# A change to a kernel

A Trainium2 kernel in raw Bass. Each change is traced through the code before it is run; then its result is given, and at the end why.

## The inputs

From the reference program:

~~~python
kernel_name = 'mk_decoder_preln_d4_seqx_r4_42b31f'
~~~

The reference program's inputs, by name, type and shape:

~~~text
x: float32 [8, 256, 256]
ctx_1024: float32 [8, 256, 256]
L0_attn_Wq: float32 [16, 16]
L0_attn_Wk: float32 [16, 16]
L0_attn_Wv: float32 [16, 16]
L0_xattn_Wq: float32 [256, 256]
L0_xattn_bq: float32 [256]
L0_xattn_Wk: float32 [256, 256]
L0_xattn_bk: float32 [256]
L0_xattn_Wv: float32 [256, 256]
L0_xattn_bv: float32 [256]
L0_xattn_Wo: float32 [256, 256]
L0_xattn_bo: float32 [256]
L0_ffn_w_router: float32 [8, 256]
L0_ffn_w_gate: float32 [8, 704, 256]
L0_ffn_w_up: float32 [8, 704, 256]
L0_ffn_w_down: float32 [8, 256, 704]
L1_attn_decay_logit: float32 [256]
L1_attn_W: float32 [256, 256]
L1_attn_b: float32 [256]
L1_attn_conv_w: float32 [256, 1, 5]
L1_attn_conv_b: float32 [256]
L1_xattn_Wq: float32 [16, 256, 16]
L1_xattn_Wk: float32 [16, 256, 16]
L1_xattn_Wv: float32 [16, 256, 16]
L1_xattn_Wo: float32 [256, 256]
L1_xattn_bo: float32 [256]
L1_ffn_w_router: float32 [256]
L1_ffn_W_qkv: float32 [768, 256]
L1_ffn_W_out: float32 [256, 256]
L1_ffn_g1: float32 [256]
L1_ffn_g2: float32 [256]
L1_ffn_W1: float32 [682, 256]
L1_ffn_W2: float32 [682, 256]
L1_ffn_W3: float32 [256, 682]
L2_attn_w_fc: float32 [256, 256]
L2_attn_w_proj: float32 [256, 256]
L2_attn_ln_g: float32 [256]
L2_attn_ln_b: float32 [256]
L2_xattn_wq: float32 [256, 1024]
L2_xattn_wk: float32 [256, 1024]
L2_xattn_wv: float32 [256, 1024]
L2_xattn_wo: float32 [1024, 256]
L2_xattn_bo: float32 [256]
L2_xattn_w1: float32 [256, 1024]
L2_xattn_b1: float32 [1024]
L2_xattn_w2: float32 [1024, 256]
L2_xattn_b2: float32 [256]
L2_xattn_ln1_g: float32 [256]
L2_xattn_ln1_b: float32 [256]
L2_xattn_ln2_g: float32 [256]
L2_xattn_ln2_b: float32 [256]
L2_ffn_Wg: float32 [8, 256]
L2_ffn_W1: float32 [8, 256, 1024]
L2_ffn_b1: float32 [8, 1024]
L2_ffn_W2: float32 [8, 1024, 256]
L2_ffn_b2: float32 [8, 256]
L3_attn_W_attn: float32 [256, 768]
L3_attn_b_attn: float32 [768]
L3_attn_W_proj: float32 [256, 256]
L3_attn_b_proj: float32 [256]
L3_attn_rel_pos_emb: float32 [16, 256, 16]
L3_xattn_weight: float32 [256, 128]
L3_xattn_kp_w: float32 [256, 256]
L3_xattn_kp_b: float32 [256]
L3_ffn_k0: bool [512, 1024]
L3_ffn_k1: bool [1024, 1024]
L3_ffn_k2: bool [1024, 256]
L3_ffn_s0: float32 []
L3_ffn_s1: float32 []
L3_ffn_s2: float32 []
~~~

## The kernel

This version passes the check below. Parts that the changes do not touch are left out, as marked.

~~~python
import itertools
from contextlib import ExitStack
import numpy as np
import concourse.bass as bass
from concourse import mybir
F32 = mybir.dt.float32
BF16 = mybir.dt.bfloat16
U8 = mybir.dt.uint8
I32 = mybir.dt.int32
U32 = mybir.dt.uint32
ALU = mybir.AluOpType
ACT = mybir.ActivationFunctionType
AX_X = mybir.AxisListType.X
P = 128
B, T, D = 8, 256, 256
TILES = B * T // P
DC = D // P
GROUPS = 4
# ... lines 19 to 21 left out
SLAB = 4096
ARENA = 9 * SLAB - 1024
# ... lines 24 to 30 left out
        self.k, self.name, self.engine, self.unit = k, name, engine, unit
        self.sem = k.ctx.enter_context(k.nc.semaphore(name))
        self.reserved = self.raised = 0
    def reserve(self, n):
        events = Events(self, self.reserved, n)
        self.reserved += n
        return events
class Events:
    def __init__(self, signal, base, n):
        self.counter, self.base, self.n = signal, base, n
# ... lines 41 to 43 left out
    def up(self):
        s = self.counter
        assert self.base <= s.raised < self.base + self.n, (s.name, s.raised, self.base, self.n)
        s.raised += 1
        s.k.last[s.engine] = (self, s.raised - self.base)
        return s.sem
# ... lines 50 to 52 left out
    def wait_ge(self, events, i=None):
        value = events.value(events.n if i is None else i)
        if value > self.seen.get(events.counter.name, 0):
            self.eng.wait_ge(events.counter.sem, value)
            self.seen[events.counter.name] = value
# ... lines 58 to 62 left out
class Uses:
    def __init__(self, k, first=0, count=8):
        self.k, self.first, self.count, self.at = k, first, count, 0
        self.table, self.counts = [], {"dve": 0, "act": 0, "sums": 0}
    def add(self, engine, banks=1, at=None):
        if at is None:
            if self.at % self.count + banks > self.count:
                self.at += self.count - self.at % self.count
            at = self.first + self.at % self.count
            self.at += banks
        self.counts[engine] += 1
        self.table.append((at, banks, engine, self.counts[engine]))
        return len(self.table) - 1
    def close(self):
        self.fill = self.k.counter("psum_filled", "pe").reserve(len(self.table))
        self.empty = {e: self.k.counter("emptied_by_" + e, e).reserve(self.counts[e]) for e in ("dve", "act")}
        self.empty["sums"] = self.k.counter("sums_divided", "dve").reserve(self.counts["sums"])
        return self
    def bank(self, u):
        at, banks = self.table[u][0:2]
        return self.k.psum[:, 512 * at:512 * (at + banks)]
    def take(self, u):
        at, banks = self.table[u][0:2]
        for j in range(at, at + banks):
            if self.k.emptied[j]:
                self.k.pe.wait_ge(*self.k.emptied[j])
            self.k.emptied[j] = self.emptied(u)
        return self.bank(u)
    def fills(self, u):
        assert self.fill.counter.raised == self.fill.base + u, (u, self.fill.counter.raised - self.fill.base)
        return self.fill.up()
    def filled(self, u):
        return self.fill, u + 1
    def empties(self, u):
        e, n = self.table[u][2:]
        assert self.empty[e].counter.raised == self.empty[e].base + n - 1, (u, e, n)
        return self.empty[e].up()
# ... lines 100 to 102 left out
    def by(self, u, engine):
        return self.table[u][2] == engine
class Core:
    def __init__(self, nc, d, ctx):
        self.nc, self.d, self.ctx = nc, d, ctx
        self.signals, self.last, self.emptied = {}, {}, [None] * 8
        self.pe, self.dve, self.act, self.pool, self.sp = (
            Queue(eng, self.counter(name + "_step", name)) for name, eng in
            (("pe", nc.tensor), ("dve", nc.vector), ("act", nc.scalar), ("pool", nc.gpsimd), ("sp", nc.sync)))
# ... lines 112 to 116 left out
        self.zT = sb("zT", [P, DC, TILES * P])
        arena = sb("arena", [P, ARENA])
        self.arena = arena[:, :]
# ... lines 120 to 150 left out
    def counter(self, name, engine, unit=1):
        if name not in self.signals:
            self.signals[name] = Signal(self, name, engine, unit)
        return self.signals[name]
    def loads(self, name, n):
        return self.counter(name, "dma", 16).reserve(n)
# ... lines 157 to 159 left out
        for mark in marks:
# ... lines 161 to 167 left out
def copied(k, engine, out, in_, scale=None, bias=None):
    nc = k.nc
    if engine == "act":
        if scale is None and bias is None:
            return nc.scalar.copy(out, in_)
        return nc.scalar.activation(out, in_, ACT.Identity, bias=0.0 if bias is None else bias,
                                    scale=1.0 if scale is None else scale)
    if scale is None and bias is None:
        return nc.vector.tensor_copy(out, in_)
    if bias is None:
        return nc.vector.tensor_scalar(out, in_, scale, None, ALU.mult)
    if scale is None:
        return nc.vector.tensor_scalar(out, in_, bias, None, ALU.add)
    return nc.vector.tensor_scalar(out, in_, scale, bias, ALU.mult, ALU.add)
# ... lines 182 to 201 left out
        k, nc, at = self.k, self.k.nc, slice(4 * g, 4 * g + 4)
# ... lines 203 to 208 left out
class Norm:
# ... lines 210 to 215 left out
        self.turned = k.counter("z_turned", "pe").reserve(DC * groups)
        self.zT = [k.counter("zT_by_" + e, e).reserve(groups) for e in ("dve", "act")]
# ... lines 218 to 222 left out
        self.done = {"z": 0, "z_act": 0, "twice": 0, "pe": GROUPS - groups, "dve": GROUPS - groups, "act": GROUPS - groups}
    def next(self, what, last):
        n = self.done[what]
        self.done[what] = max(n, last + 1)
# ... lines 227 to 233 left out
        for mark in x_in:
# ... lines 235 to 238 left out
    def dve_z(self, last):
# ... lines 240 to 243 left out
    def act_z(self, last):
# ... lines 245 to 250 left out
    def dve_zT(self, last):
# ... lines 252 to 254 left out
    def copy_turned(self, g, c):
        k = self.k
        q, engine = ((k.dve, "dve"), (k.act, "act"))[c]
        if self.gain:
            q.wait_ge(self.gain_in)
        q.wait_ge(self.turned, DC * g + c + 1)
        copied(k, engine, k.zT[:, c, 512 * g:512 * g + 512], k.psum[:, 512 * (6 + c):512 * (7 + c)],
               self.gain[0][:, c:c + 1] if self.gain else None,
               self.gain[1][:, c:c + 1] if self.gain else None).then_inc(self.zT[c].up(), 1)
    def pool_final(self, g):
        k, nc, at = self.k, self.k.nc, slice(4 * g, 4 * g + 4)
# ... lines 266 to 278 left out
    def act_twice(self, last):
        k = self.k
        self.act_z(last)
        if self.gain:
            for g in self.next("twice", last):
                if g >= 2:
                    self.act_zT(g - 2)
                    k.act.wait_ge(self.turned, DC * (g - 1))
# ... lines 287 to 293 left out
    def act_zT(self, last):
# ... lines 295 to 299 left out
    def pe_zT(self, last):
        k, nc = self.k, self.k.nc
        for g in self.next("pe", last):
# ... lines 303 to 307 left out
            for c in range(DC):
# ... lines 309 to 315 left out
                t.then_inc(self.turned.up(), 1)
# ... lines 317 to 321 left out
class StoreResult:
    def __init__(self, k):
        self.k, self.stored = k, k.loads("out_stored", GROUPS)
# ... lines 325 to 329 left out
    def sp_final(self, g, *x_in):
        k = self.k
        for mark in x_in:
            k.sp.wait_ge(*mark)
        k.nc.sync.dma_start(k.d["out"].rearrange("(i p) c -> p i c", p=P)[:, 4 * g:4 * g + 4, :],
                            k.x[:, 4 * g:4 * g + 4, :]).then_inc(self.stored.up(), 16)
        if g == GROUPS - 1:
            k.sp.wait_ge(self.stored)
class Bias:
    def __init__(self, k, norm, row):
        self.k, self.norm, self.row = k, norm, row
# ... lines 341 to 343 left out
        for mark in row_in + tuple(self.norm.z_in(TILES - 1)):
# ... lines 345 to 348 left out
class Product:
    def __init__(self, k, uses, norm, srcT, w, bias):
        self.k, self.uses, self.norm, self.srcT, self.w, self.bias = k, uses, norm, srcT, w, bias
        self.pairs = [uses.add("dve") for _ in range(TILES // 2)]
    def x_in(self, g):
        return self.uses.emptied(self.pairs[2 * g + 1])
    def pe(self, ready):
        k, nc, chunks = self.k, self.k.nc, self.w.shape[1]
        for n, u in enumerate(self.pairs):
            for mark in ready(2 * n):
                k.pe.wait_ge(*mark)
            bank = self.uses.take(u)
            for j in range(2):
                i = 2 * n + j
                pairs = [(self.srcT[:, c, P * i:P * i + P], self.w[:, c, :]) for c in range(chunks)]
                mm = products(nc, bank[:, D * j:D * j + D], pairs)
            mm.then_inc(self.uses.fills(u), 1)
            if n % 2:
                self.norm.pe_final(n // 2)
# ... lines 368 to 383 left out
class Features:
    def __init__(self, k, uses, dst, wT, src, groups=GROUPS, bias=None):
        self.k, self.uses, self.dst, self.wT, self.src, self.groups, self.bias = k, uses, dst, wT, src, groups, bias
        self.use = []
        for _ in range(groups):
            self.add(("dve", "act"))
    def add(self, engines):
        self.use.append([self.uses.add(engines[m % 2]) for m in range(DC)])
    def done(self, g):
        return [self.uses.emptied(u) for u in self.use[g]]
    def pe(self, g, ready):
        k = self.k
        for mark in ready:
            k.pe.wait_ge(*mark)
        for m, u in enumerate(self.use[g]):
            products(k.nc, self.uses.take(u), [(self.wT[:, c, P * m:P * m + P], self.src[:, c, 512 * g:512 * g + 512])
                                               for c in range(self.src.shape[1])]).then_inc(self.uses.fills(u), 1)
    def empty(self, g, engine):
        k = self.k
        q = k.dve if engine == "dve" else k.act
        for m, u in enumerate(self.use[g]):
            if self.uses.by(u, engine):
                q.wait_ge(*self.uses.filled(u))
                copied(k, engine, self.dst[:, m, 512 * g:512 * g + 512], self.uses.bank(u),
                       bias=None if self.bias is None else self.bias[:, m:m + 1]).then_inc(self.uses.empties(u), 1)
# ... lines 409 to 412 left out
class Turn:
    def __init__(self, k, uses, src, dst, tiles, scale=None, bias=None):
        self.k, self.uses, self.src, self.dst, self.scale, self.bias = k, uses, src, dst, scale, bias
        self.use = []
        for _ in range(tiles // 4):
            self.add()
    def add(self):
        self.use.append([self.uses.add(("dve", "act")[c]) for c in range(DC)])
    def done(self, g):
        return [self.uses.emptied(u) for u in self.use[g]]
    def pe(self, g, *ready):
        k = self.k
        for mark in ready:
            k.pe.wait_ge(*mark)
        for c, u in enumerate(self.use[g]):
            bank = self.uses.take(u)
            for j in range(4):
                t = k.nc.tensor.transpose(bank[:, P * j:P * j + P], self.src[:, 4 * g + j, P * c:P * c + P], k.ident)
            t.then_inc(self.uses.fills(u), 1)
    def empty(self, g, engine, c):
        k = self.k
        q, u = (k.dve if engine == "dve" else k.act), self.use[g][c]
        q.wait_ge(*self.uses.filled(u))
        copied(k, engine, self.dst[:, c, 512 * g:512 * g + 512], self.uses.bank(u),
               None if self.scale is None else self.scale[:, c:c + 1],
               None if self.bias is None else self.bias[:, c:c + 1]).then_inc(self.uses.empties(u), 1)
# ... lines 439 to 466 left out
        for mark in ready(b):
            k.pe.wait_ge(*mark)
        bank = use.take(u)
# ... lines 470 to 475 left out
        for mark in ready(b):
            k.pe.wait_ge(*mark)
        bank = use.take(u)
# ... lines 479 to 482 left out
def spectra_out(k, engine, use, uses, dst, halves):
    q = k.dve if engine == "dve" else k.act
    for b, u in uses:
        if use.by(u, engine):
            q.wait_ge(*use.filled(u))
            copied(k, engine, dst[:, :, b, :], use.bank(u).rearrange("p (a n) -> p a n", a=halves)).then_inc(use.empties(u), 1)
class L0Context:
    def __init__(self, k, uses):
        self.k, self.uses, slab, d = k, uses, k.slab, k.d
# ... lines 492 to 505 left out
class L0Attention(Stage):
# ... lines 507 to 514 left out
        self.norm = Norm(k)
# ... lines 516 to 535 left out
        k, nc, pe, use = self.k, self.k.nc, self.k.pe, self.uses
# ... lines 537 to 568 left out
        k, act, use, context = self.k, self.k.act, self.uses, self.context
# ... lines 570 to 579 left out
    def dve(self):
        k, nc, dve, use = self.k, self.k.nc, self.k.dve, self.uses
# ... lines 582 to 592 left out
        for mark in self.norm.zT_in(GROUPS - 1):
            dve.wait_ge(*mark)
        nc.vector.reduce_sum(self.sumT.rearrange("p (c b) -> p c b", c=DC),
                             k.zT[:, :, :].rearrange("p c (b t) -> p c b t", b=B), AX_X).then_inc(self.summed.up(), 1)
# ... lines 597 to 627 left out
class L0Autocorrelation(Stage):
# ... lines 629 to 636 left out
        self.bq, self.bk, self.bv = (self.rows[:, D * n:D * n + D] for n in range(3))
        self.bo = slab[6][:, 2816:3072]
# ... lines 639 to 652 left out
        self.norm = Norm(k, turned=False)
        self.bias = Bias(k, self.norm, self.bo)
# ... lines 655 to 672 left out
        k, nc, pe, use = self.k, self.k.nc, self.k.pe, self.uses
# ... lines 674 to 681 left out
        bank, w = use.take(self.w_turn), k.small[:, 384 + 3 * T:384 + 4 * T]
# ... lines 683 to 686 left out
        bank = use.take(self.w_spec)
# ... lines 688 to 700 left out
        self.product.norm = self.next.norm
        self.product.pe(lambda i: [use.emptied(self.out[2 * (i // 4) + 1])])
    def act(self):
        k, nc, act, use = self.k, self.k.nc, self.k.act, self.uses
# ... lines 705 to 710 left out
        nc.scalar.activation(w, corr, ACT.Exp, bias=neg, scale=1.0 / HD).then_inc(self.exps.up(), 1)
# ... lines 712 to 729 left out
        nc, dve, at = self.k.nc, self.k.dve, slice(1024 * n, 1024 * n + 1024)
# ... lines 731 to 743 left out
    def dve(self):
        k, nc, dve, use = self.k, self.k.nc, self.k.dve, self.uses
# ... lines 746 to 751 left out
        cols = k.slab[6][:, 3200:3328]
# ... lines 753 to 770 left out
        for u, dst in ((self.w_turn, self.wT), (self.w_spec, self.wf)):
            dve.wait_ge(*use.filled(u))
            nc.vector.tensor_copy(dst, use.bank(u)[:, 0:256].rearrange("p (a r) -> p a r", a=2)).then_inc(use.empties(u), 1)
# ... lines 774 to 792 left out
        k, nc, pool, use = self.k, self.k.nc, self.k.pool, self.uses
# ... lines 794 to 814 left out
class Router:
    def __init__(self, k, uses, norm, fetched, tiles, capacity, renormalise):
        self.k, self.uses, self.norm, self.fetched = k, uses, norm, fetched
# ... lines 818 to 843 left out
    def pe(self):
        k, nc, pe, use = self.k, self.k.nc, self.k.pe, self.uses
        pe.wait_ge(self.fetched)
        bank = use.take(self.use_logits)
        for i in range(TILES):
            self.norm.pe_zT(i // 4)
            for mark in self.norm.zT_in(i // 4):
                pe.wait_ge(*mark)
            mm = products(nc, bank[:, E * i:E * i + E], [(k.zT[:, c, P * i:P * i + P], self.wr[:, c, :]) for c in range(DC)])
        mm.then_inc(use.fills(self.use_logits), 1)
        pe.wait_ge(self.chosen)
        bank, flat = use.take(self.use_counts), self.hot.rearrange("p k i e -> p (k i e)")
        nc.tensor.matmul(bank[:, 0:256], k.earlier, flat, start=True, stop=True)
        nc.tensor.matmul(bank[:, 256:512], k.all_ones, flat, start=True, stop=True).then_inc(use.fills(self.use_counts), 1)
        bank, N = use.take(self.use_rows), 2 * TILES
        for c in range(N):
            pe.wait_ge(self.one_hot, c // 8 + 1)
            mm = nc.tensor.matmul(bank[:, 0:2 * self.tiles], self.low[:, c, :], self.parts[:, c, :],
                                  start=(c == 0), stop=(c == N - 1))
        mm.then_inc(use.fills(self.use_rows), 1)
# ... lines 864 to 877 left out
        k, nc, dve, use = self.k, self.k.nc, self.k.dve, self.uses
# ... lines 879 to 888 left out
        per_tile, before, place = (scratch[:, 768 + 256 * n:1024 + 256 * n] for n in range(3))
        by_expert, bank = "p (e n) -> p e n", use.bank(self.use_counts)
# ... lines 891 to 936 left out
    def invert(self):
        k, nc, dve, use, tiles, N = self.k, self.k.nc, self.k.dve, self.uses, self.tiles, 2 * TILES
# ... lines 939 to 951 left out
        number, second, empty = (k.slab[8][:, 2624 + 48 * n:2624 + 48 * n + tiles] for n in range(3))
        bank = use.bank(self.use_rows)
# ... lines 954 to 961 left out
        nc.vector.tensor_tensor(self.choice, empty, number, ALU.add).then_inc(self.routed.up(), 1)
# ... lines 963 to 981 left out
class Mixture(Stage):
    def rows_shared(self, per, blocks, ring=2):
# ... lines 984 to 990 left out
        self.per = per
# ... lines 992 to 1014 left out
    def sp_combine(self, dram):
        k = self.k
        rows = dram.rearrange("(r i p) c -> p r i c", p=P, r=2)
        for stored in self.y_stored:
            k.sp.wait_ge(stored)
# ... lines 1020 to 1049 left out
        cols = self.cols = k.d["L0_ffn_w"].shape[2]
        I = self.I = next(n for n in range(cols) if 2 * DC * n + tiles_of(n) * D == cols)
# ... lines 1052 to 1055 left out
        self.up = [w[:, DC * I:2 * DC * I].rearrange("p (c i) -> p c i", c=DC) for w in self.wbuf]
        self.down = [w[:, 2 * DC * I:cols].rearrange("p (m n) -> p m n", m=MT) for w in self.wbuf]
        at = cols * self.RING
# ... lines 1059 to 1070 left out
        self.norm = Norm(k)
# ... lines 1072 to 1090 left out
        at = min(P * m, self.I - P)
        return slice(at, at + P)
    def pe_turn(self, j):
        k, nc, use = self.k, self.k.nc, self.uses
# ... lines 1095 to 1101 left out
        bank, at = self.uses.take(self.gu[j][n]), self.half * n
# ... lines 1103 to 1107 left out
        k, nc, use = self.k, self.k.nc, self.uses
# ... lines 1109 to 1116 left out
        k, nc, use = self.k, self.k.nc, self.uses
        for u in self.hid_use[j]:
            k.pe.wait_ge(*use.emptied(u))
        bank = use.take(self.y_use[j])
        products(nc, bank[:, 0:D], [(self.hidT[j % 2][:, m, :], self.down[j % self.RING][:, m, :]) for m in range(self.MT)]).then_inc(use.fills(self.y_use[j]), 1)
    def pe(self):
        pe, use = self.k.pe, self.uses
        self.router.pe()
        self.pe_turn(0)
        for j in range(BLOCKS + 1):
            if j < BLOCKS:
                pe.wait_ge(self.ring[j % self.RING], j // self.RING + 1)
                pe.wait_ge(*use.emptied(self.turn[j]))
                self.pe_half(j, 0)
            if j:
                self.pe_hidden(j - 1)
            if j < BLOCKS:
                self.pe_half(j, 1)
                self.pe_turn(j + 1)
            if j:
                self.pe_out(j - 1)
        self.finals("pe")
# ... lines 1139 to 1232 left out
class L1Context:
# ... lines 1234 to 1248 left out
    def done(self):
        return self.keys.done(GROUPS - 1) + self.pairs.done()
    def pool(self):
        self.k.nc.gpsimd.memset(self.values, 0.0).then_inc(self.cleared.up(), 1)
# ... lines 1253 to 1279 left out
    def pe(self):
        k, nc, pe, use = self.k, self.k.nc, self.k.pe, self.uses
        pe.wait_ge(self.fetch.loaded)
        self.norm.pe_zT(GROUPS - 1)
        for g in range(GROUPS):
            self.context.keys.pe(g, [(self.context.fetch.loaded,)])
        for n, u in enumerate(self.out):
            self.context.pairs.pe_pair(n)
            pe.wait_ge(self.state_in, n // 2 + 1)
            pe.wait_ge(self.conv_in, n // 2 + 1)
            if n >= TILES // 4:
                pe.wait_ge(self.pool_conv_in, n // 2 - GROUPS // 2 + 1)
            bank = use.take(u)
            for j in range(2):
                i, out = 2 * n + j, bank[:, D * j:D * j + D]
                for c in range(DC):
                    nc.tensor.matmul(out, self.state[:, c, P * i:P * i + P], self.w[:, c, :], start=(c == 0), stop=(c == DC - 1))
                for c in range(DC):
                    mm = nc.tensor.matmul(out[:, P * c:P * c + P], self.conv[:, c, P * i:P * i + P], k.ident,
                                          start=False, stop=True, skip_group_check=True)
            mm.then_inc(use.fills(u), 1)
            if n % 2:
                self.next.norm.pe_final(n // 2)
# ... lines 1303 to 1381 left out
class PairValues:
# ... lines 1383 to 1387 left out
    def add(self, engine):
        self.use.append(self.uses.add(engine))
    def done(self):
        return [self.uses.emptied(u) for u in self.use[-2:]]
    def pe(self, ready):
        for n in range(len(self.use)):
            for mark in ready(2 * n):
                self.k.pe.wait_ge(*mark)
            self.pe_pair(n)
    def pe_pair(self, n):
        k, u = self.k, self.use[n]
        bank = self.uses.take(u)
        for j in range(2):
            i = 2 * n + j
            pairs = [(self.src[:, c, P * i:P * i + P], self.w[:, c, :]) for c in range(DC)]
            mm = products(k.nc, bank[:, D * j:D * j + D], pairs)
        mm.then_inc(self.uses.fills(u), 1)
    def empty(self, engine, cleared):
        for n in range(len(self.use)):
            self.empty_pair(n, engine, cleared)
    def empty_pair(self, n, engine, cleared):
        k, u = self.k, self.use[n]
        q = k.dve if engine == "dve" else k.act
        if self.uses.by(u, engine):
            q.wait_ge(*cleared)
            q.wait_ge(*self.uses.filled(u))
            copied(k, engine, self.dst[:, 16 * n:16 * n + 16, 0:3:2, :],
                   self.uses.bank(u).rearrange("p (x n e) -> p x n e", n=2, e=HD)).then_inc(self.uses.empties(u), 1)
class Queries:
# ... lines 1417 to 1421 left out
    def add(self):
        self.use.append([self.uses.add(("dve", "act")[m % 2]) for m in range(DC)])
    def done(self, g):
        return [self.uses.emptied(u) for u in self.use[g]]
    def pe(self, g, ready):
        k = self.k
        for mark in ready:
            k.pe.wait_ge(*mark)
        for m, u in enumerate(self.use[g]):
            products(k.nc, self.uses.take(u), [(self.wT[:, c, P * m:P * m + P], self.src[:, c, 512 * g:512 * g + 512])
                                               for c in range(self.src.shape[1])]).then_inc(self.uses.fills(u), 1)
    def empty(self, g, engine):
        k = self.k
        q, m = (k.dve, 0) if engine == "dve" else (k.act, 1)
        u = self.use[g][m]
        q.wait_ge(*self.uses.filled(u))
        for p in range(2):
            last = copied(k, engine, self.dst[p][:, m, 512 * g:512 * g + 512], self.uses.bank(u), k.head_scale[:, p:p + 1],
                          None if self.bias is None else self.bias[:, 2 * p + m:2 * p + m + 1])
        last.then_inc(self.uses.empties(u), 1)
class Attention:
# ... lines 1443 to 1471 left out
    def done(self, n):
        return self.uses.emptied(self.at_sum[n])
# ... lines 1474 to 1477 left out
    def heads(self, h):
        n, t, keys, chunks = self.groups[h // 2]
# ... lines 1480 to 1484 left out
    def minus_top(self, h):
        per = 4 * len(self.groups[h // 2][3])
        return self.k.small[:, 1024 + 8 * (h % 4):1024 + 8 * (h % 4) + per]
    def pe_score(self, h):
        k, nc, use = self.k, self.k.nc, self.uses
        n, t, keys, chunks = self.groups[h // 2]
# ... lines 1491 to 1496 left out
        for head, s, p, c, at in self.heads(h):
            strip = slice(32 * s, 32 * s + 32)
# ... lines 1499 to 1515 left out
    def pe_total(self, g):
        k, nc, use = self.k, self.k.nc, self.uses
        n, t, keys, chunks = self.groups[g]
# ... lines 1519 to 1522 left out
        for c in chunks:
            for p in range(2):
                for a, kt in enumerate(keys):
                    for s in range(4):
                        turned, at = at_of[c, p, s]
# ... lines 1528 to 1536 left out
    def pe(self, before, between={}):
        for mark in before:
            self.k.pe.wait_ge(*mark)
        U = self.units
        for h in range(U + 4):
            if h in between:
                between[h]()
            if h < U:
                self.pe_score(h)
            if 2 <= h < U + 2:
                self.pe_turn(h - 2)
            if self.total_at(h) is not None:
                self.pe_total(self.total_at(h))
    def act_exp(self, h):
        k, nc, act, use = self.k, self.k.nc, self.k.act, self.uses
        n, t, keys, chunks = self.groups[h // 2]
# ... lines 1553 to 1588 left out
    def dve_turned(self, h):
# ... lines 1590 to 1592 left out
        for s, u in enumerate(self.at_turn[h]):
# ... lines 1594 to 1596 left out
            nc.vector.tensor_copy(self.turned[h % 4][:, 512 * s:512 * s + 512], use.bank(u)).then_inc(use.empties(u), 1)
        if h % 2 and self.last_of(g):
# ... lines 1599 to 1601 left out
            if n >= 2:
                dve.wait_ge(*self.done(n - 2))
# ... lines 1604 to 1624 left out
class L1Attention(Stage):
    def __init__(self, k):
# ... lines 1627 to 1634 left out
        scores, turned = ([s[n][:, 1024 * m:1024 * m + 1024] for m in range(4)] for n in (2, 3))
# ... lines 1636 to 1639 left out
    def pe(self):
        self.k.pe.wait_ge(self.fetch.loaded)
        for g in range(GROUPS):
            self.norm.pe_zT(g)
            self.queries.pe(g, self.norm.zT_in(g))
        self.attention.pe(self.before)
        self.product.norm = self.next.norm
        self.product.pe(lambda i: [self.attention.done(i // 4 * 4 + 3)])
# ... lines 1648 to 1662 left out
    def sp(self):
        self.k.sp.wait_ge(*self.attention.done(TILES - 1))
        self.next.fetch.sp()
class L1MixtureOfDepths(Stage):
    EPS = 1e-6
    def __init__(self, k):
# ... lines 1669 to 1720 left out
        scores, turned = ([a[:, 0:1024], a[:, 1024:2048], b[:, 0:1024], b[:, 1024:2048]] for a, b in
# ... lines 1722 to 1769 left out
    def pe_out(self, n):
        k, use, u = self.k, self.uses, self.out_use[n]
        k.pe.wait_ge(*self.attention.done(2 * n + 1))
# ... lines 1773 to 1983 left out
    def pool(self):
        k, nc, pool = self.k, self.k.nc, self.k.pool
        for n in range(6):
            nc.gpsimd.memset(self.values[:, 512 * n:512 * n + 512], 0.0).then_inc(self.cleared.up(), 1)
# ... lines 1988 to 1999 left out
class L2Attention(Stage):
# ... lines 2001 to 2030 left out
    def pe_score(self, v):
# ... lines 2032 to 2036 left out
        for j in range(self.MT // 2):
            m, us = self.MT // 2 * half + j, self.score_use[v][2 * j:2 * j + 2]
            banks = [use.take(u) for u in us]
# ... lines 2040 to 2064 left out
    def pe(self):
        self.k.pe.wait_ge(self.fetch.loaded)
        for v in range(len(self.units) + 1):
            if v < len(self.units):
                self.pe_score(v)
            if v:
                self.pe_total(v - 1)
# ... lines 2072 to 2122 left out
class L2Cosine(Stage):
    HEAD = 64
    def __init__(self, k):
# ... lines 2126 to 2160 left out
        def context():
            for _ in range(2):
                self.k_use.append(u.add("dve", 2))
                self.v_use.append(u.add("act", 2))
        def queries():
            self.q_use.extend(u.add("dve", 2) for _ in range(2))
        context()
        queries()
        self.again = Turn(k, u, k.z, k.zT, 0, scale=g2, bias=b2n)
        for b in range(B):
            self.kv_use.append([u.add("dve") for _ in range(MT // 4)])
            self.qT_use.append([u.add("act") for _ in range(MT // 2)])
            if b + 1 < B:
                context()
            self.oT_use.append([u.add("act") for _ in range(MT // 2)])
            if b + 1 < B:
                queries()
# ... lines 2178 to 2181 left out
        for g in range(GROUPS + 1):
            if g < GROUPS:
                if g == 1:
                    self.again.add()
                self.h_use.append([u.add("act") for _ in range(MT)])
            if g:
                self.out_use.append([u.add("dve") for _ in range(2)])
        u.close()
        self.ctx_normed = k.counter("ctx_normed", "dve").reserve(TILES)
        self.mlp_loaded = k.loads("mlp_weights_loaded", 2)
# ... lines 2192 to 2210 left out
    def pe_queries(self, b):
        for i in (2 * b, 2 * b + 1):
            self.pe_rows(self.q_use[i], self.wq, self.k.zT, i)
    def pe(self):
# ... lines 2215 to 2220 left out
        for mark in self.ctx_turn.done(GROUPS - 1) + self.norm.zT_in(GROUPS - 1):
# ... lines 2222 to 2265 left out
        for g in range(GROUPS + 1):
            if g < GROUPS:
                if g == 1:
                    self.again.pe(GROUPS - 1, (self.renormed, GROUPS))
                for mark in self.again.done(g):
                    pe.wait_ge(*mark)
                for m, u in enumerate(self.h_use[g]):
                    products(nc, use.take(u), [(self.w1[:, c, P * m:P * m + P], k.zT[:, c, 512 * g:512 * g + 512])
# ... lines 2274 to 2304 left out
    def act(self):
# ... lines 2306 to 2310 left out
        self.norm.act_zT(GROUPS - 1)
        for mark in self.ctx_turn.done(GROUPS - 1) + self.norm.zT_in(GROUPS - 1):
# ... lines 2313 to 2349 left out
    def dve_unit(self, r, dst, u, free):
# ... lines 2351 to 2359 left out
        nc.vector.tensor_tensor(dst.rearrange("p (h e) -> p h e", h=H), heads,
# ... lines 2361 to 2375 left out
    def dve(self):
# ... lines 2377 to 2388 left out
        self.norm.dve_zT(GROUPS - 1)
        for mark in self.ctx_turn.done(GROUPS - 1) + self.norm.zT_in(GROUPS - 1):
# ... lines 2391 to 2436 left out
    def pool(self):
# ... lines 2438 to 2445 left out
        self.pool_bias(k.z, self.bo, 0, self.z_biased)
        for b in range(B):
# ... lines 2448 to 2450 left out
            if b < GROUPS - 1:
                self.pool_bias(k.z, self.bo, b + 1, self.z_biased)
# ... lines 2453 to 2468 left out
class L2Mixture(Mixture):
    def __init__(self, k):
# ... lines 2471 to 2480 left out
        hid = k.arena[:, 4 * SLAB:4 * SLAB + 2 * 4352]
        self.hid = [hid[:, 4352 * n:4352 * n + MT * CAPACITY].rearrange("p (m t) -> p m t", m=MT) for n in range(2)]
        self.b1_flat, self.b1 = k.small[:, 0:E * MT], k.small[:, 0:E * MT].rearrange("p (e m) -> p e m", e=E)
        self.b2_flat = k.arena[:, 4 * SLAB + 2 * 4352:4 * SLAB + 2 * 4352 + E * D]
# ... lines 2485 to 2489 left out
        tail = k.arena[:, 4 * SLAB + 2 * 4352 + E * D:4 * SLAB + 2 * 4352 + E * D + 2 * D + 32]
# ... lines 2491 to 2493 left out
        for e in range(E):
            self.h_use.append([[u.add("act") for _ in range(MT)] for _ in range(2)])
# ... lines 2496 to 2498 left out
            self.y_use.append([u.add("dve") for _ in range(RT)])
        u.close()
        self.biases_in = k.loads("expert_biases", 2)
        self.ring = [k.loads(f"expert_weights{n}", E) for n in range(2)]
# ... lines 2503 to 2516 left out
    def empty_turn(self, e, engine):
        k, use = self.k, self.uses
        q, c = (k.dve, 0) if engine == "dve" else (k.act, 1)
        if e < E:
# ... lines 2521 to 2524 left out
            copied(k, engine, self.rowsT[e % 2][:, c, :], use.bank(u)[:, 0:CAPACITY]).then_inc(use.empties(u), 1)
    def pe(self):
# ... lines 2527 to 2529 left out
        for e in range(E):
# ... lines 2531 to 2534 left out
            for half in range(2):
                span = slice(self.half * half, self.half * half + self.half)
# ... lines 2537 to 2551 left out
    def pe_strips(self, e):
        nc, use, u, per = self.k.nc, self.uses, self.strip_use[e], self.MT // 4
        bank = use.take(u)
        for j in range(per):
            for s in range(4):
                mm = nc.tensor.matmul(bank[32 * s:32 * s + 32, 0:D], self.hid[e % 2][:, per * s + j, CAPACITY - 32:CAPACITY],
                                      self.w2[e % 2][:, per * s + j, :], start=(j == 0), stop=(j == per - 1))
        mm.then_inc(use.fills(u), 1)
    def act(self):
# ... lines 2561 to 2564 left out
        for e in range(E):
            for half in range(2):
                span = slice(self.half * half, self.half * half + self.half)
# ... lines 2568 to 2578 left out
            copied(k, "act", self.strips[e % 2], use.bank(u)[:, 0:D]).then_inc(use.empties(u), 1)
# ... lines 2580 to 2621 left out
        self.finals("pool")
    def sp(self):
        k, nc, sp = self.k, self.k.nc, self.k.sp
        for out, src in ((self.b1_flat, k.d["L2_ffn_b1"]), (self.b2_flat, k.d["L2_ffn_b2"].to_broadcast([P, E * D]))):
            nc.sync.dma_start(out, src).then_inc(self.biases_in.up(), 16)
        self.store_rows()
        for e in range(E):
            if e >= 2:
                sp.wait_ge(*self.uses.filled(self.y_use[e - 2][-1]))
            nc.sync.dma_start(self.w1[e % 2], by_chunk(k.d["L2_ffn_W1"][e])).then_inc(self.ring[e % 2].up(), 16)
# ... lines 2632 to 2638 stand in the diff
        self.bo, cols = s[0][:, 3328:3584], s[0][:, 3584:3590]
# ... lines 2640 to 2671 stand in the diff
        self.before = self.queries.done(GROUPS - 1) + self.keys.done(GROUPS - 1) + self.pairs.done()
# ... lines 2673 to 2684 stand in the diff
        pe.wait_ge(self.fetch.loaded)
# ... lines 2686 to 2728 stand in the diff
        self.product.act()
    def dve(self):
        use = self.uses
        self.projected("dve")
# ... lines 2733 to 2738 stand in the diff
        k, nc, pool = self.k, self.k.nc, self.k.pool
        pool.wait_ge(self.fetch.loaded)
# ... lines 2741 to 2772 stand in the diff
        self.k, s, d = k, k.slab, k.d
        self.ctxT = s[6].rearrange("p (c t) -> p c t", c=DC)
        self.taps, self.kp, self.kb = s[7][:, 0:256], weight(s[7], 256, DC, D), s[7][:, 768:1024]
        self.tf = s[7][:, 1024:1536].rearrange("p (a n) -> p a n", a=2)
        self.gain = s[8][:, 0:2048].rearrange("p (b n) -> p b n", b=B)
        self.mean = k.small[:, 0:16].rearrange("p (c b) -> p c b", c=DC)
        self.terms = [s[3 + n][:, 0:2560].rearrange("p (j b n) -> p j b n", j=5, b=2) for n in range(2)]
        self.out = [s[5][:, 512 * n:512 * n + 512].rearrange("p (b n) -> p b n", b=2) for n in range(4)]
        self.fetch = Fetch(k, (self.taps, d["L3_xattn_weightT"]), (self.kp, by_chunk(d["L3_xattn_kp_wT"])),
                           (self.kb, d["L3_xattn_kp_b"].to_broadcast([P, D])), *[(self.ctxT[:, c, :], d[f"ctxT_{c}"]) for c in range(DC)])
        self.norm = Norm(k, turned=False)
        u = self.uses = Uses(k, count=6)
        self.tf_use, self.gain_use = u.add("dve"), [u.add("dve") for _ in range(B // 2)]
        self.spec_use, self.out_use = [], []
        for n in range(B // 2):
            self.spec_use.append([u.add("dve") for _ in range(2)])
            self.out_use.append([u.add("dve") for _ in range(2)])
# ... lines 2790 to 2823 left out
    def act(self):
        self.norm.act_z(GROUPS - 1)
# ... lines 2826 to 2830 left out
    def dve(self):
# ... lines 2832 to 2835 left out
        self.norm.dve_z(GROUPS - 1)
# ... lines 2837 to 2877 left out
class BinaryFeedForward(Stage):
    def __init__(self, k):
# ... lines 2880 to 2892 left out
        h1 = k.arena[:, 2 * SLAB:5 * SLAB]
# ... lines 2894 to 2903 left out
        self.h_use, self.second_use, self.third_use = [[u.add("act") for _ in range(MT)]], [], []
        for g in range(GROUPS):
            if g + 1 < GROUPS:
                self.h_use.append([u.add("act") for _ in range(MT)])
            self.second_use.append([u.add("act") for _ in range(MT)])
            self.third_use.append([u.add("dve") for _ in range(2)])
# ... lines 2910 to 2932 left out
    def pe_first(self, g, ms=slice(None)):
# ... lines 2934 to 2940 left out
    def pe(self):
        k, nc, pe, use, MT = self.k, self.k.nc, self.k.pe, self.uses, self.MT
        pe.wait_ge(self.w0_in)
        self.pe_first(0, slice(0, 6))
        self.norm.pe_zT(GROUPS - 1)
        self.pe_first(0, slice(6, MT))
# ... lines 2947 to 2995 left out
    def act(self):
        k, nc, act, use, MT = self.k, self.k.nc, self.k.act, self.uses, self.MT
        self.norm.act_zT(GROUPS - 1)
# ... lines 2999 to 3012 left out
    def dve_split_z(self, g):
        k, nc, dve, use = self.k, self.k.nc, self.k.dve, self.uses
        for c in range(DC):
# ... lines 3016 to 3020 left out
            nc.vector.tensor_copy(x, k.zT[:, c, 512 * g:512 * g + 512]).then_inc(self.z_exact.up(), 1)
# ... lines 3022 to 3037 left out
    def dve(self):
        k, nc, dve, use = self.k, self.k.nc, self.k.dve, self.uses
        self.norm.dve_zT(GROUPS - 1)
# ... lines 3041 to 3088 left out
def begin(k, first):
    nc, d = k.nc, k.d
    x_loaded = [k.loads(f"x_loaded{g}", 1) for g in range(GROUPS)]
    constants, tables_in = k.loads("constants_loaded", 3), k.counter("constants_set", "pool").reserve(3)
    masks_in = k.counter("masks_written", "dve").reserve(2)
    k.fourier_loaded, k.zeroed = k.loads("fourier_loaded", 2), k.loads("zeroed", 2)
# ... lines 3095 to 3133 left out
def layouts(inputs):
# ... lines 3135 to 3163 left out
    for w in ("bq", "bk", "bv", "bo"):
# ... lines 3165 to 3208 left out
    for w in ("bo", "b2"):
# ... lines 3210 to 3218 left out
    o["L3_attn_bo"] = a["L3_attn_b_proj"][None]
    o["L3_attn_cols"] = np.concatenate([columns(a["L3_attn_b_attn"]), ], 1)
    rel = a["L3_attn_rel_pos_emb"].transpose(0, 2, 1)
    by_head = np.zeros((DC, P // HD, HD, 2, T), f)
    for n in range(P // HD):
        by_head[:, n, :, n % 2] = rel.reshape(DC, P // HD, HD, T)[:, n]
    o["L3_attn_rel"] = by_head.transpose(1, 2, 0, 3, 4).reshape(P, -1)
# ... lines 3226 to 3243 left out
~~~

## The check

Each version is built for the chip and then run in the instruction-level simulator with its race detector on. The run must end, and the outputs must be finite and agree with the reference within bounds. A version can fail by a data race, a semaphore race, a deadlock, NaN or inf, wrong values, a read of memory that it has not written, or a refusal by the build. The simulator fills memory that was never written with NaN and refuses most reads of bytes that still belong to an earlier tile.

## Change 1, to the kernel above

~~~diff
--- before.py
+++ after.py
@@ -2632,7 +2632,7 @@
             nc.sync.dma_start(self.w2[e % 2], by_chunk(k.d["L2_ffn_W2"][e])).then_inc(self.ring[e % 2].up(), 16)
         self.sp_combine(k.l2_out)
 class L3Attention(Stage):
-    HG, SLOTS = 8, 4
+    HG, SLOTS, QUERIES_BEHIND, VALUES_BEHIND = 8, 4, 1, (3, 5)
     def __init__(self, k):
         self.k, s, d = k, k.slab, k.d
         self.w, self.wo = weight(s[0], 1024, DC, 3 * D), weight(k.small, 512, DC, D)
@@ -2640,32 +2640,41 @@
         self.bv = cols[:, 4:6]
         self.q = [s[n].rearrange("p (c t) -> p c t", c=DC) for n in (1, 2)]
         self.kT = s[3].rearrange("p (c t) -> p c t", c=DC)
-        self.rel_flat, self.rel = s[2][:, 0:4 * T], s[2][:, 0:4 * T].rearrange("p (c n r) -> p c n r", c=DC, n=2)
+        rel = s[0][:, 0:4 * T]
+        self.rel = rel.rearrange("p (c n r) -> p c n r", c=DC, n=2)
         self.bq, self.cols = k.small[:, 1408:1412], cols
         self.values = k.arena[:, 4 * SLAB:4 * SLAB + 6144]
-        self.staged = [k.arena[:, 6 * SLAB + 2048 * n:6 * SLAB + 2048 * n + self.HG * T] for n in range(self.SLOTS)]
-        self.wide = [s[6], s[7]]
+        staged = k.arena[:, 6 * SLAB:6 * SLAB + 6144]
+        self.staged = [staged[:, 0:2048], staged[:, 2048:4096], staged[:, 4096:5120], staged[:, 5120:6144]]
+        self.wide = [[s[5][:, 2048:4096], s[7][:, 2048:4096]], self.staged[0:2]]
         self.narrow = [[s[8][:, 0:1024], s[8][:, 1024:2048]], [s[8][:, 2048:3072], s[0][:, 0:1024]]]
         self.fetch = Fetch(k, (self.w, by_chunk(d["L3_attn_W"])), (self.wo, by_chunk(d["L3_attn_Wo"])),
-                           (self.bo, d["L3_attn_bo"].to_broadcast([P, D])), (cols, d["L3_attn_cols"]))
+                           (self.bo, d["L3_attn_bo"].to_broadcast([P, D])), (cols, d["L3_attn_cols"]), (rel, d["L3_attn_rel"]))
         self.norm = Norm(k)
         u = self.uses = Uses(k)
-        self.keys = Features(k, u, self.kT, self.w[:, :, D:2 * D], k.zT, bias=cols[:, 2:4])
+        self.keys = Features(k, u, self.kT, self.w[:, :, D:2 * D], k.zT, 0, bias=cols[:, 2:4])
         self.areas = [(b, a, c) for b in range(B) for a in range(2) for c in range(DC)]
-        self.area_use = [[u.add(("dve", "act")[n % 2]) for n in range(4)] for _ in self.areas]
-        self.queries = Queries(k, u, self.q, self.w[:, :, 0:D], k.zT, bias=self.bq)
+        self.area_use = []
+        self.queries = Queries(k, u, self.q, self.w[:, :, 0:D], k.zT, 0, bias=self.bq)
         v = self.values.rearrange("p (x n e) -> p x n e", n=3, e=HD)
-        self.pairs = PairValues(k, u, v, self.w[:, :, 2 * D:3 * D], k.zT, TILES)
+        self.pairs = PairValues(k, u, v, self.w[:, :, 2 * D:3 * D], k.zT, 0)
+        for g in range(GROUPS):
+            self.keys.add(("dve", "act"))
+            for j in range(8):
+                self.area_use.append([u.add(("dve", "act")[n % 2]) for n in range(4)])
+                if j == self.QUERIES_BEHIND:
+                    self.queries.add()
+                if j in self.VALUES_BEHIND:
+                    self.pairs.add(("dve", "act")[self.VALUES_BEHIND.index(j)])
         self.bias_use = u.add("dve")
         z_flat = k.z[:, :, :].rearrange("p i c -> p (i c)")
         scores = [z_flat[:, 1024 * m:1024 * m + 1024] for m in range(4)]
-        turned = [a[:, 1024 * m:1024 * m + 1024] for a in (s[5][:, 2048:4096], s[0][:, 1024:3072]) for m in range(2)]
+        turned = self.staged[2:4] + [s[0][:, 1024 + 1024 * m:2048 + 1024 * m] for m in range(2)]
         self.attention = Attention(k, u, CAUSAL_WORK, self.q, self.kT, v, k.zT, scores, turned, positions=self.position)
         self.bias = Bias(k, self.norm, self.bo)
         self.product = Product(k, u, None, k.zT, self.wo, self.bias)
         u.close()
-        self.rel_loaded = k.loads("distances_loaded", 1)
-        self.cleared = k.counter("values_cleared", "pool").reserve(1)
+        self.cleared = k.counter("values_cleared", "pool").reserve(6)
         self.bias_in = k.counter("query_bias_scaled", "pool").reserve(1)
         self.stored = [k.loads(f"positions_stored{n}", len(self.areas) // self.SLOTS) for n in range(self.SLOTS)]
         self.pos_loaded = [k.loads(f"positions_loaded{n}", 4 * B // 2) for n in range(2)]
@@ -2673,12 +2682,13 @@
     def dist(self, a):
         return T - P * a
     def area(self, n):
-        return self.staged[n % self.SLOTS][:, 0:self.HG * self.dist(self.areas[n][1])]
+        return self.staged[n % self.SLOTS]
     def position(self, t, a, h):
         b = t // 2
         self.k.pe.wait_ge(self.pos_loaded[b % 2], 4 * (b // 2) + 4)
         if a < t % 2 or t % 2 == 0:
-            return self.wide[b % 2][:, T * h + P * (t % 2):T * h + P * (t % 2) + P]
+            at = T * (h % 8) + P * (t % 2)
+            return self.wide[b % 2][h // 8][:, at:at + P]
         return self.narrow[b % 2][h // 8][:, P * (h % 8):P * (h % 8) + P]
     def pe(self):
         k, nc, pe, use = self.k, self.k.nc, self.k.pe, self.uses
@@ -2686,43 +2696,49 @@
         for g in range(GROUPS):
             self.norm.pe_zT(g)
             self.keys.pe(g, self.norm.zT_in(g))
-        pe.wait_ge(self.rel_loaded)
-        for n, (b, a, c) in enumerate(self.areas):
-            for mark in self.keys.done(b // 2):
+            for mark in self.keys.done(g):
                 pe.wait_ge(*mark)
-            banks, dist = [use.take(u) for u in self.area_use[n]], self.dist(a)
-            for s, u in enumerate(self.area_use[n]):
-                strip = slice(32 * s, 32 * s + 32)
-                nc.tensor.matmul(banks[s][:, 0:2 * dist], self.kT[strip, c, T * b + P * a:T * b + P * a + P],
-                                 self.rel[strip, c, :, 0:dist], start=True, stop=True).then_inc(use.fills(u), 1)
-        for g in range(GROUPS):
-            self.queries.pe(g, [])
-        self.pairs.pe(lambda i: [])
+            for j in range(8):
+                self.pe_area(8 * g + j)
+                if j == self.QUERIES_BEHIND:
+                    self.queries.pe(g, [])
+                if j in self.VALUES_BEHIND:
+                    self.pairs.pe_pair(2 * g + self.VALUES_BEHIND.index(j))
         products(nc, use.take(self.bias_use)[:, 0:D], [(self.bv[:, c:c + 1].to_broadcast([P, P]), self.wo[:, c, :])
                                                        for c in range(DC)]).then_inc(use.fills(self.bias_use), 1)
         self.attention.pe(self.before)
         self.product.norm = self.next.norm
         self.product.pe(lambda i: [self.attention.done(i // 4 * 4 + 3)])
+    def pe_area(self, n):
+        use, (b, a, c) = self.uses, self.areas[n]
+        banks, dist = [use.take(u) for u in self.area_use[n]], self.dist(a)
+        for s, u in enumerate(self.area_use[n]):
+            strip = slice(32 * s, 32 * s + 32)
+            self.k.nc.tensor.matmul(banks[s][:, 0:2 * dist], self.kT[strip, c, T * b + P * a:T * b + P * a + P],
+                                    self.rel[strip, c, :, 0:dist], start=True, stop=True).then_inc(use.fills(u), 1)
+    def empty_area(self, n, engine):
+        q, use, dist = self.k.dve if engine == "dve" else self.k.act, self.uses, self.dist(self.areas[n][1])
+        if n >= self.SLOTS:
+            q.wait_ge(self.stored[n % self.SLOTS], n // self.SLOTS)
+        for s, u in enumerate(self.area_use[n]):
+            if use.by(u, engine):
+                q.wait_ge(*use.filled(u))
+                copied(self.k, engine, self.area(n)[:, 2 * s * dist:2 * s * dist + 2 * dist],
+                       use.bank(u)[:, 0:2 * dist], 0.25).then_inc(use.empties(u), 1)
     def projected(self, engine):
         q = self.k.dve if engine == "dve" else self.k.act
-        head, use = (self.norm.dve_zT if engine == "dve" else self.norm.act_zT), self.uses
         q.wait_ge(self.fetch.loaded)
-        for g in range(GROUPS):
-            head(g)
+        (self.norm.dve_z if engine == "dve" else self.norm.act_z)(GROUPS - 1)
+        q.wait_ge(self.bias_in)
+        for g in range(GROUPS):
+            (self.norm.dve_zT if engine == "dve" else self.norm.act_zT)(g)
             self.keys.empty(g, engine)
-        for n, (b, a, c) in enumerate(self.areas):
-            dist = self.dist(a)
-            if n >= self.SLOTS:
-                q.wait_ge(self.stored[n % self.SLOTS], n // self.SLOTS)
-            for s, u in enumerate(self.area_use[n]):
-                if use.by(u, engine):
-                    q.wait_ge(*use.filled(u))
-                    copied(self.k, engine, self.area(n)[:, 2 * s * dist:2 * s * dist + 2 * dist],
-                           use.bank(u)[:, 0:2 * dist], 0.25).then_inc(use.empties(u), 1)
-        q.wait_ge(self.bias_in)
-        for g in range(GROUPS):
-            self.queries.empty(g, engine)
-        self.pairs.empty(engine, (self.cleared, 1))
+            for j in range(8):
+                self.empty_area(8 * g + j, engine)
+                if j == self.QUERIES_BEHIND:
+                    self.queries.empty(g, engine)
+                if j in self.VALUES_BEHIND:
+                    self.pairs.empty_pair(2 * g + self.VALUES_BEHIND.index(j), engine, (self.cleared,))
     def act(self):
         self.projected("act")
         self.attention.act(self.before)
@@ -2733,6 +2749,8 @@
         self.k.dve.wait_ge(*use.filled(self.bias_use))
         self.k.nc.vector.tensor_tensor(self.bo, use.bank(self.bias_use)[:, 0:D], self.bo,
                                        ALU.add).then_inc(use.empties(self.bias_use), 1)
+        for stored in self.stored[2:]:
+            self.k.dve.wait_ge(stored)
         self.attention.dve(self.before)
         self.product.dve()
     def pool(self):
@@ -2741,32 +2759,35 @@
         nc.gpsimd.tensor_scalar(self.bq[:, 0:2], self.cols[:, 0:2], k.head_scale[:, 0:1], None, ALU.mult)
         nc.gpsimd.tensor_scalar(self.bq[:, 2:4], self.cols[:, 0:2], k.head_scale[:, 1:2], None,
                                 ALU.mult).then_inc(self.bias_in.up(), 1)
-        nc.gpsimd.memset(self.values, 0.0).then_inc(self.cleared.up(), 1)
+        for n in range(6):
+            nc.gpsimd.memset(self.values[:, 1024 * n:1024 * n + 1024], 0.0).then_inc(self.cleared.up(), 1)
         self.bias.pool(self.uses.emptied(self.bias_use))
         self.product.pool()
     def load_positions(self, b):
         k, nc = self.k, self.k.nc
         for c in range(DC):
-            for a, dst in ((0, self.wide[b % 2][:, self.HG * T * c:self.HG * T * c + self.HG * T]), (1, self.narrow[b % 2][c])):
+            for a, dst in ((0, self.wide[b % 2][c]), (1, self.narrow[b % 2][c])):
                 row = self.HG * self.dist(a)
                 skewed = bass.AP(k.positions[b][a][c].tensor, 0, [[row - 1, P], [1, row]])
                 nc.sync.dma_start(dst, skewed).then_inc(self.pos_loaded[b % 2].up(), 16)
     def sp(self):
         k, nc, sp, use = self.k, self.k.nc, self.k.sp, self.uses
-        nc.sync.dma_start(self.rel_flat, k.d["L3_attn_rel"]).then_inc(self.rel_loaded.up(), 16)
         for n, (b, a, c) in enumerate(self.areas):
             for u in self.area_use[n][-2:]:
                 sp.wait_ge(*use.emptied(u))
             nc.sync.dma_start(k.positions[b][a][c], self.area(n)).then_inc(self.stored[n % self.SLOTS].up(), 16)
+            if n == 6 * self.SLOTS - 1:
+                for stored in self.stored:
+                    sp.wait_ge(stored, 1)
+                self.load_positions(0)
         for stored in self.stored:
             sp.wait_ge(stored)
-        self.load_positions(0)
         self.load_positions(1)
         per = self.attention.units // B
         for b in range(2, B):
             sp.wait_ge(*use.filled(self.attention.at_score[per * (b - 1) - 1]))
             self.load_positions(b)
-        sp.wait_ge(*use.filled(self.attention.at_score[per * B - 1]))
+        sp.wait_ge(*self.attention.done(TILES - 1))
         self.next.fetch.sp()
 class L3Convolution(Stage):
     def __init__(self, k):
~~~

### Trace

1. The diff in order.
 - Constants: `QUERIES_BEHIND = 1`, `VALUES_BEHIND = (3, 5)`.
 - `rel` moves from `s[2][:, 0:1024]` to `s[0][:, 0:1024]` and joins `Fetch`; `rel_loaded` goes.
 - `staged` becomes 2048, 2048, 1024, 1024 columns from 6·SLAB. `wide[0]` is the upper halves of `s[5]` and `s[7]`; `wide[1]` is `staged[0:2]`.
 - `keys`, `queries` and `pairs` start with 0 uses. The PSUM uses are added interleaved per group.
 - `turned` becomes `staged[2:4]` plus `s[0][:, 1024:3072]`. `cleared` reserves 6.
 - `area` and `position` are re-indexed.
 - `pe` and `projected` interleave through `pe_area`, `empty_area` and `empty_pair`. All z work and the `bias_in` wait move first.
 - `dve` waits `self.stored[2:]`; `pool` clears in six pieces.
 - `load_positions(0)` is issued at n = 23; the fetch for the next stage waits `attention.done(TILES - 1)`.

2. Area sizes. `areas` is ordered (b, a, c), so n%4 = 0, 1 has a = 0 and dist 256; n%4 = 2, 3 has a = 1 and dist 128. An area is 8·dist = 2048 or 1024 columns, exactly the length of `staged[n % 4]`. The last strip, s = 3, writes 6·dist to 8·dist: 1536:2048 or 768:1024. Everything fits, and the stored row length agrees with `row = self.HG * self.dist(a)`.

3. Map in columns. `values` is `s[4]` plus `s[5]` 0:2048. `staged` is `s[6]` plus `s[7]` 0:2048. `wide[0]` is `s[5]` 2048:4096 and `s[7]` 2048:4096. `narrow` is `s[8]` 0:3072 and `s[0]` 0:1024. `w` is `s[0]` 1024:2560; `bo` and `cols` are 3328:3590. `q` is `s[1]`, `s[2]`; `kT` is `s[3]`. The deliberate overlaps are `rel` with `narrow[1][1]`, `w` with `turned[2:4]`, `staged[0:2]` with `wide[1]`, and `staged[2:4]` with `turned[0:2]`. ARENA ends at 3072 of `s[8]`, which is respected.

4. Order of uses. The constructor adds, per group, keys 2, areas 0-1 (8), queries 2, areas 2-3 (8), a pair, areas 4-5 (8), a pair, areas 6-7 (8): 38. PE calls `keys.pe`, then `pe_area(8*g+j)`, with `queries.pe` behind j = 1 and `pe_pair(2*g + index)` behind 3 and 5. These are the same order, so the assert in `fills` holds. For g = 3 the areas are 24 to 31 and the pairs 6 and 7. The total is 4·38 + 1 = 153; before it was 8 + 128 + 8 + 8 + 1 = 153, so later banks are unchanged.

5. Emptying. Per group DVE takes key m = 0, strips 0 and 2 of each area, query m = 0 behind area 1, and the first pair behind area 3. ACT takes the odd members and the second pair behind area 5. `empty_pair` skips a pair of the other engine. Both counters rise in table order. `pairs.done()` takes `use[-2:]`, now pair 6 (DVE) and pair 7 (ACT), so it still covers both engines.

6. Do the zero arguments fit? `Features` prints `groups`. The constructors of `Queries` and `PairValues` are left out; both have printed `add` methods with the signatures used here. Nothing printed shows a clash.

7. Do norm turns into banks 6 and 7 collide with areas? In group 0, uses 30 and 31 sit there, and `pe_zT(1)` comes after use 37. `copy_turned` reads `k.psum[:, 512 * (6 + c):...]`. The waits inside `pe_zT` (303 to 315) are left out. Banks 6 and 7 are tracked in `k.emptied`, but that line does not show the wait in `pe_zT` itself. In the other direction, `keys.pe(g, self.norm.zT_in(g))` waits for both zT copies before keys(1) takes banks 38%8 = 6 and 7. This direction closes; the first rests on the left-out lines, with nothing printed against it.

8. Cycle over slots and banks? Area 4 is emptied after `stored[0]` reaches 1. SP stores area 0 once its last two uses are emptied, needing nothing later. Area n+2 needs the banks of area n, whose emptying needs the store of n-4. Area 31 waits `stored[3]` at 7, the store of 27. At the group edge, PE needs z, and in `projected` both engines call for all z before any zT; DVE and ACT reach `zT(g)` after emptying group g-1, all of which PE has already issued. `bias_in` needs only the fetch. No cycle.

9. Early load. At n = 23 SP waits `stored` ≥ 1 on each slot, that is stores 0 to 3, exactly b = 0's four DRAM arrays. The Trainium skill's page on DMA warns that two DMAs in flight sharing one semaphore can satisfy a wait wrongly. Store 4 is issued only after its area is emptied, and both engines waited `stored[0]` ≥ 1 before emptying it; one store per counter is in flight. The destinations are `wide[0]` and `s[8]` 0:2048, touched by none of areas 24 to 31, `values` or `turned`. L2 mixture's printed remnants, from 4·SLAB on, are read before x and thus before z is complete, and area 23 depends on `dve_z(GROUPS - 1)`.

10. Load 1 follows full waits on all four `stored`, eight each. Store 31 implies its matmuls read `rel`, so `s[0]` 0:1024 may be overwritten, and all `staged[0:2]` reads have landed. Loads b ≥ 2 wait for the filled scores through batch b-2. `position` with `T * (h % 8)` and `h // 8` reads the piece loaded for c = h//8, as the old contiguous index did.

11. `turned[0:2]` overlap stores of slots 2 and 3. DVE waits `self.stored[2:]` in full before `attention.dve`; the printed turned copy is on DVE. For `turned[2:4]` over `w`, `self.before` contains the last queries and pairs, hence every read of `w`. PE is in order for matmuls, and those marks follow completion.

12. Queries now write `q` while areas run. The old `rel` would have been overwritten in `s[2]`, but it now lies in `s[0]`. PE waits `fetch.loaded` before the first area, so `rel` has arrived. Is `s[0]` 0:1024 free when the fetch is issued in the previous stage? The L2 slab layout and the place of the fetch are left out. The same fetch already writes 1024:2560 of that slab, but no printed line settles the first quarter.

13. Clear and bias. Six memsets of 1024 cover 6144 columns, and `(self.cleared,)` waits all six, so pool cores' partial progress does not matter. `bias_in` precedes every query copy. z is finished before the attention reuses it as scores, since the keys need zT.

14. Next fetch. It writes `s[7]` 0:1024 and `s[6]`, now holding `turned[0]` and `wide[1]`. The old mark, last scores filled, would be too early for `turned`. The new one, `attention.done(TILES - 1)`, follows the last total, which reads `turned`; `Product` also treats index 4g+3 as the last of its group. Nothing in L3 attention needs that fetch, so no cycle arises.

15. Weighing. Counts, use order, sizes and overlaps all agree. The riskiest new access is `turned[0:2]` on top of staged stores, closed by `for stored in self.stored[2:]` and by the later fetch mark. The residual risks are the left-out waits in `pe_zT` and the L2 occupancy of `s[0]` 0:1024. The forecast is that the version passes.

Verdict before the run: it passes the check (chance of passing: 83 in 100).

### Result

The version passed the check. It also gave the right result on a Trainium2 chip.

## Why change 1 passed

A near version failed with a data race:

~~~text
RaceCondition: Single-core race (core 0)
WRITE(arena) without proper synchronization with prior op WRITE(arena) which is DVE instruction #1955, but this WRITE is only synchronized with DVE instructions through #1953. The current op is SDMA packets on HWDGE queue of SP (qSPDynamicHW) engines 0,1,2,3,4,5,6,7,8,9,10,11,12,13,14,15 (#207 on engine 0).
Prior Instruction I-17581 : DVE TensorCopy wait:S[values_summed]>=61 out=[dt.float32@arena_set+28672:[[35840, 128], [1, 512]]] in=[dt.float32@psum_set+2048:[[4096, 128], [1, 512]]]  update:S[emptied_by_dve]++1
[cut]
~~~

From that version to this one:

~~~diff
--- before.py
+++ after.py
@@ -2788,5 +2788,5 @@
             sp.wait_ge(*use.filled(self.attention.at_score[per * (b - 1) - 1]))
             self.load_positions(b)
-        sp.wait_ge(*use.filled(self.attention.at_score[per * B - 1]))
+        sp.wait_ge(*self.attention.done(TILES - 1))
         self.next.fetch.sp()
 class L3Convolution(Stage):
~~~

The change puts `turned[0:2]` on `self.staged[2:4]`, so `turned[0]` is `s[7]` columns 0:1024. `L3Convolution` fetches into those columns: `taps` 0:256, the `kp` weight 256:768 and `kb` 768:1024. It also fetches `ctxT` into `s[6]`, which is now `wide[1]`. The old mark, `at_score[per * B - 1]` filled, shows that PE finished the last scores, but not the last turns and totals after them. DVE copies into `turned` may still be outstanding.

The near version kept that mark. The message names a DVE `TensorCopy` to arena element 28672, which is 7 × 4096, 512 columns wide, from PSUM element 2048 (bank 4). That fits the copy into `turned[0]`. The SP transfer was ordered only through DVE instruction #1953, while the copy is #1955. The message does not name the transfer; it is likely `taps` or `kp`, since `kb` starts at column 768.

`sp.wait_ge(*self.attention.done(TILES - 1))` waits for the last tile's sum to be emptied, after the totals that consume the turned tiles. The rule comes from the code and the message: a DMA may overwrite a buffer that compute engines write and read only after a mark that follows its last writer and reader there. `for stored in self.stored[2:]` guards the other end, where stores still read those slots. No run shows it removed.

The trace in hindsight. The forecast was right. Step 14 decided it: it found the old mark "too early for `turned`", which the near version confirms. Step 8 is false in "Area n+2 needs the banks of area n": area 2 uses 12 to 15, banks 4 to 7. Area 0 held banks 2 to 5 and area 1 held 6, 7, 0 and 1, so area 2 needs two banks from each. Its finding of no cycle stands, because either area's emptying needs only stores of earlier areas. Steps 6, 7, 9 and 12 rested partly on left-out constructors, waits or the L2 layout, and step 14 on `pe_total`, which is printed only in part. The pass settles for this build and simulation the doubts about banks 6 and 7 and about `s[0]` 0:1024.

To carry over. When a scratch buffer moves onto columns that the next stage's fetch overwrites, check that the fetch waits on a mark after the buffer's last writer and reader. A mark of an earlier step, such as scores filled, does not cover copies made later on another engine.
